# Two mixture-of-experts layers joined by a gated sequence-mixing stage

A Trainium2 kernel in raw Bass, and a series of changes to it. Each change is traced through the code, then its result is given.

Each of two layers normalizes 2048 tokens into `xn`, picks one expert per token, ranks the tokens of each expert by matmuls, and scatters their rows into `disp`. A loop over eight experts then loads 320 rows at a time, turns them by PE transposes, and runs two matmul chains around a Gelu, with fp32 values split into a high and a low part. The results are turned back and scattered into `x1` or `out`, and between the layers a stage with a convolution and a running sum updates `xt`. Each engine has its own instruction stream, and semaphores counted per layer order the streams. At run time `at_width` picks, from the counts in `taken`, how many token columns the matmuls of an expert cover.

## The inputs

The reference program's inputs, by name, type and shape:

~~~text
L0_attn_x: float32 [2, 1024, 512]
L0_attn_Wu: float32 [512, 512]
L0_attn_bu: float32 [512]
L0_attn_Wv: float32 [512, 512]
L0_attn_bv: float32 [512]
L0_attn_Wg1: float32 [128, 512]
L0_attn_bg1: float32 [128]
L0_attn_Wg2: float32 [512, 128]
L0_attn_bg2: float32 [512]
L0_attn_conv_w: float32 [512, 1, 3]
L0_attn_conv_b: float32 [512]
L0_ffn_gate_weight: float32 [8, 512]
L0_ffn_wi: float32 [8, 512, 2048]
L0_ffn_wo: float32 [8, 2048, 512]
~~~

## The kernel

This version passes the check below. Parts that the changes do not touch are left out, as marked.

~~~python
from contextlib import ExitStack
import concourse.bass as bass
from concourse import mybir
ALU = mybir.AluOpType
ACT = mybir.ActivationFunctionType
F32 = mybir.dt.float32
F32R = mybir.dt.float32r
BF16 = mybir.dt.bfloat16
I32 = mybir.dt.int32
AX_X = mybir.AxisListType.X
P = 128
BATCH, SEQ, D = 2, 1024, 512
T = BATCH * SEQ
TILES = T // P
DC = D // P
E, INTER = 8, 2048
CAP = 320
SLOTS = E * CAP
PARTS = [(0, 128), (128, 128), (256, 64)]
WIDTHS = (224, 256, 288, CAP)
GROUP = 4
GROUPS = TILES // GROUP
GT = GROUP * P
UNIT = 512
UNITS = INTER // UNIT
HALF = 256
STEPS = INTER // HALF
ICS = HALF // P
DH = D // 4
ROW = D + 4
W_COL, STD_COL, MEAN_COL, TOKEN_COL = range(D, ROW)
EPS = 1e-5
KB = 1024
GATE0, BU0, BV0, BG20, CB0, BG10, CW0, SMALL = 0, 32, 36, 40, 44, 48, 49, 64
def build_kernel(nc, x, wuT, wvT, wg1T, wg2T, small_in, wi, wo, out):
    x_tiles = x.rearrange("b (n p) d -> p (b n) d", p=P)
    out_tiles = out[0:T, :].rearrange("(n p) d -> p n d", p=P)
    disp = nc.dram_tensor("disp", [SLOTS + T, ROW], F32, kind="Internal").ap()
    x1 = nc.dram_tensor("x1", [T + SLOTS, D], F32, kind="Internal").ap()
    with ExitStack() as ctx:
        base = (nc.sbuf_base + 31) // 32 * 32
        top = [base]
        def at(name, shape, dt, offset):
            return nc.alloc_sbuf_tensor_at(name, shape, dt, offset=offset)
        def size(shape, dt):
            n = 2 if dt is BF16 else 4
            for s in shape[1:]:
                n *= s
            return (n + 31) // 32 * 32
        def put(name, shape, dt):
            t = at(name, shape, dt, top[0])
            top[0] += size(shape, dt)
            return t
        a_xt = top[0]
        xt = put("xt", [P, TILES, D], F32)
        a_xn = top[0]
        xn = put("xn", [P, TILES, ROW], F32)
        wu = [put(f"wu{k}", [P, DC, D], F32R) for k in "hl"]
        wv = [put(f"wv{k}", [P, DC, D], F32R) for k in "hl"]
        wg1 = [put(f"wg1{k}", [P, DC, DH], F32R) for k in "hl"]
        wg2 = [put(f"wg2{k}", [P, D], F32R) for k in "hl"]
        ident = put("ident", [P, P], F32)
        tri = put("tri", [P, P], BF16)
        ones = put("ones", [P, P], BF16)
        desc = put("desc", [P, E, GROUP], F32)
        slot0 = put("slot0", [P, E, GROUP], F32)
        spare = put("spare", [P, TILES], F32)
        small = put("small", [P, SMALL], F32)
        expo = put("expo", [P, TILES], F32)
        mv = put("mv", [P, TILES, 2], F32)
        var = put("var", [P, TILES], F32)
        rstd = put("rstd", [P, TILES], F32)
        neg_mean = put("neg_mean", [P, TILES], F32)
        shift = put("shift", [P, TILES], F32)
        to_row = put("to_row", [P, TILES], I32)
        taken = put("taken", [P, E], I32)
        slot_rows = put("slot_rows", [P, SLOTS // P], F32)
        res_row = put("res_row", [P, len(PARTS)], I32)
        slot_w = put("slot_w", [P, len(PARTS)], F32)
        carry = put("carry", [P, DC], F32)
        stats = put("stats", [P, GROUP, 6], F32)
        one_col = put("one_col", [P, 1], F32)
        shared = top[0]
        raw_wi = [put(f"raw_wi{k}", [P, DC, UNIT], F32) for k in range(2)]
        raw_wo = [put(f"raw_wo{k}", [P, DC, UNIT], F32) for k in range(2)]
# ... lines 86 to 89 left out
        a_gel = top[0]
        gel = put("gel", [P, 2, ICS, CAP], F32)
        hth = put("hth", [P, 2, ICS, CAP], F32R)
        htl = put("htl", [P, 2, ICS, CAP], F32R)
        dth = put("dth", [P, DC, CAP], F32R)
        dtl = put("dtl", [P, DC, CAP], F32R)
        dtok = put("dtok", [P, len(PARTS), ROW], F32)
        eoT = put("eoT", [P, DC, CAP], F32)
        ffn_top = top[0]
        top[0] = a_gel
        zeros = put("zeros", [P, SLOTS // P // 4 * TOKEN_COL], F32)
        xTt = put("xTt", [P, 2, DC, GT], F32)
        lgT = put("lgT", [E, GT], F32)
        each = [P, E, GROUP]
        lg = put("lg", each, F32)
        sel = put("sel", [P, 2, E, GROUP], F32)
        ohb = put("ohb", [P, 2, E, GROUP], BF16)
        r8 = put("r8", [P, 2, E, GROUP], F32)
        t4 = put("t4", [P, 2, 9, GROUP], F32)
        before = put("before", [P, GROUPS + 1, E], BF16)
        so_far = put("so_far", [P, E], F32)
        assert top[0] <= ffn_top
# ... lines 112 to 129 left out
        acc = [ctx.enter_context(nc.psum_tensor(f"acc{k}", [P, 512], F32)) for k in range(4)]
        psH = [ctx.enter_context(nc.psum_tensor(f"psH{k}", [P, 512], F32)) for k in range(2)]
        psT = [ctx.enter_context(nc.psum_tensor(f"psT{k}", [P, 512], F32)) for k in range(2)]
        ps_logitT = [acc[k][0:E, :] for k in (0, 1)]
        ps_logit = [acc[k][:, 0:GROUP * E] for k in (0, 1)]
        ps_rank = [acc[k][:, 0:GROUP * E] for k in (2, 3)]
        def sem(name):
            return ctx.enter_context(nc.semaphore(name))
        class Layer:
            def __init__(self, n):
                self.var_done = sem(f"var_done{n}")
                self.rstd_done = sem(f"rstd_done{n}")
                self.xn_done = sem(f"xn_done{n}")
                self.cols_done = sem(f"cols_done{n}")
                self.slots_set = sem(f"slots_set{n}")
# ... lines 145 to 226 left out
        HELD = [(0, psT[0]), (2, psH[1]), (1, psT[1])]
        RING = 1 + 3 * DC
        @block.sync
        def _(sp):
# ... lines 231 to 239 left out
            def load_wi(s, e, u, k):
                sp.dma_start(raw_wi[k][:, :, :],
                             wi[bass.ds(e, 1), :, u * UNIT:(u + 1) * UNIT]
                             .rearrange("a (c p) i -> p (a c) i", p=P)).then_inc(s.wi_in[k], 16)
            def load_wo(s, e, u, k):
                sp.dma_start(raw_wo[k][:, :, :],
                             wo[bass.ds(e, 1), u * UNIT:(u + 1) * UNIT, :]
                             .rearrange("a (c p) d -> p (a c) d", p=P)).then_inc(s.wo_in[k], 16)
            for n, s in enumerate(layers):
# ... lines 249 to 258 left out
                if n == 0:
                    sp.dma_start(x1[0:T, :], x.rearrange("b l d -> (b l) d")).then_inc(s.kept, 16)
                    sp.wait_ge(s.xn_done, GROUPS)
                    sp.dma_start(raw_u[0][:, :, :], wuT.rearrange("(c p) r -> p c r", p=P)).then_inc(w_raw_in, 16)
                    sp.dma_start(raw_u[1][:, :, :], wvT.rearrange("(c p) r -> p c r", p=P)).then_inc(w_raw_in, 16)
# ... lines 264 to 268 left out
                def ahead(e, k, s=s):
                    done = e * STEPS + 2 * (k + 1)
                    sp.wait_ge(s.wi_lo, done)
                    load_wi(s, e + (k + 2) // UNITS, (k + 2) % UNITS, k % 2)
                    sp.wait_ge(s.wo_lo, done)
                    load_wo(s, e + (k + 2) // UNITS, (k + 2) % UNITS, k % 2)
# ... lines 275 to 291 left out
        def _(pool):
            pool.memset(ident[:, :], 0.0).then_inc(pool_const, 1)
            pool.memset(tri[:, :], 1.0).then_inc(pool_const, 1)
            pool.memset(ones[:, :], 1.0).then_inc(pool_const, 1)
            pool.memset(expo[:, :], -0.5).then_inc(pool_const, 1)
            pool.wait_ge(pool_const, 4)
# ... lines 298 to 301 left out
            pool.iota(desc[:, :, :], [[-1, E], [0, GROUP]], base=E, channel_multiplier=0,
                      allow_small_or_imprecise_dtypes=True).then_inc(pool_const, 1)
            pool.iota(slot0[:, :, :], [[CAP, E], [0, GROUP]], base=-1, channel_multiplier=0,
                      allow_small_or_imprecise_dtypes=True).then_inc(pool_const, 1)
            pool.iota(spare[:, :], [[P, TILES]], base=SLOTS, channel_multiplier=1,
# ... lines 307 to 309 left out
            def power(g, var_sem, rstd_sem):
                pool.wait_ge(var_sem, g + 1)
                q = slice(g * GROUP, (g + 1) * GROUP)
                pool.tensor_tensor(rstd[:, q], var[:, q], expo[:, q], ALU.pow).then_inc(rstd_sem, 1)
                pool.wait_ge(rstd_sem, 2 * g + 1)
                pool.tensor_tensor(shift[:, q], neg_mean[:, q], rstd[:, q], ALU.mult).then_inc(rstd_sem, 1)
            def columns(g, s):
                pool.wait_ge(s.rstd_done, 2 * g + 2)
                q = slice(g * GROUP, (g + 1) * GROUP)
                pool.tensor_tensor(xn[:, q, STD_COL], var[:, q], rstd[:, q], ALU.mult).then_inc(s.cols_done, 1)
                pool.tensor_copy(xn[:, q, MEAN_COL], mv[:, q, 0]).then_inc(s.cols_done, 1)
            def scatter(g, s):
                pool.wait_ge(s.rows_done, g + 1)
                pool.wait_ge(s.xn_done, g + 1)
                pool.wait_ge(s.slots_set, 1)
                pool.wait_ge(s.rows_set, 16)
                pool.wait_ge(s.cols_done, 2 * g + 2)
                if s is layers[0] and g == 0:
                    pool.wait_ge(zero_out, 64)
                for t in range(g * GROUP, (g + 1) * GROUP):
                    pool.indirect_dma_start(disp[:, :], bass.IndirectOffsetOnAxis(ap=to_row[:, t:t + 1], axis=0),
                                            xn[:, t, :], None).then_inc(s.scattered, 16)
            def load_tokens(s, e):
                pool.dma_start(dtok[:, 0:2, :], disp[bass.ds(e * CAP, 256), :]
                               .rearrange("(c p) d -> p c d", p=P)).then_inc(s.dtok_in, 16)
                pool.dma_start(dtok[0:64, 2, :], disp[bass.ds(e * CAP + 256, 64), :]).then_inc(s.dtok_in, 16)
            def set_rows(s):
                pool.dma_start(disp[0:SLOTS, TOKEN_COL].rearrange("(p r) -> p r", p=P),
                               slot_rows[:, :], allow_slow_non_contiguous=True).then_inc(s.rows_set, 16)
            s0 = layers[0]
            for n, s in enumerate(layers):
# ... lines 341 to 348 left out
                if n == 0:
                    for g in range(GROUPS):
                        power(g, s.var_done, s.rstd_done)
                        columns(g, s)
                    for g in range(GROUPS):
                        scatter(g, s)
                else:
                    pool.wait_ge(n_var, 1)
                    for c in (0, SEQ + 1):
                        pool.memset(xT[:, :, c:c + 1], 0.0).then_inc(n_pad, 1)
                    power(0, n_var, n_rstd)
                    for g in range(GROUPS + 2):
                        if g + 1 < GROUPS:
                            power(g + 1, n_var, n_rstd)
                        if g >= 2:
                            power(g - 2, s.var_done, s.rstd_done)
                            columns(g - 2, s)
                    for g in range(GROUPS):
                        scatter(g, s)
                pool.wait_ge(s.taken_done, 1)
                pool.memset(dtok[64:P, 2, :], 0.0).then_inc(s.slots_set, 1)
                pool.wait_ge(s.slots_set, 2)
                pool.wait_ge(s.scattered, 16 * TILES)
                load_tokens(s, 0)
                pool.wait_ge(s.kept, 16 if n == 0 else 16 * GROUPS)
                target = (x1, out)[n]
                def expert(e, last, s=s, target=target):
                    pool.wait_ge(s.tokT_done, DC * e + DC)
                    pool.wait_ge(s.xr_done, 3 * e + 3)
                    pool.wait_ge(s.meta, 2 * e + 2)
                    load_tokens(s, 0 if last else e + 1)
                    for i, (k, bank) in enumerate(HELD):
                        m = PARTS[k][1]
                        pool.wait_ge(s.out_dve, 3 + 3 * e + i + 1)
                        pool.sem_inc(s.may_send, 1)
                        pool.indirect_dma_start(target[:, :],
                                                bass.IndirectOffsetOnAxis(ap=res_row[0:m, k:k + 1], axis=0),
                                                eotok[0:m, k, :], None).then_inc(s.res_out, 16)
                    pool.wait_ge(s.res_out, 48 * e + 48)
                    pool.sem_inc(s.eotok_free, 1)
                with pool.Fori(0, E - 1) as e:
                    expert(e, False)
                expert(E - 1, True)
        @block.scalar
        def _(act):
            copy = ACT.Copy
            for n, s in enumerate(layers):
                act.sem_inc(s.gelu_done, ICS)
                act.sem_inc(s.eoT_done, 1)
                def norm(g, rstd_sem, xn_sem, tiles=GROUP):
                    act.wait_ge(rstd_sem, 2 * (g + 1))
                    for t in range(g * GROUP, g * GROUP + tiles):
                        ins = act.activation(xn[:, t, 0:D], xt[:, t, :], ACT.Identity,
                                             bias=shift[:, t:t + 1], scale=rstd[:, t:t + 1])
                    ins.then_inc(xn_sem, 1)
                def copy_tokens(g, s=s):
                    for c in range(DC):
                        act.wait_ge(s.xT_done, DC * g + c + 1)
                        if c == 0 and g >= 2:
                            act.wait_ge(s.logits_done, g - 1)
                        act.activation(xTt[:, g % 2, c, :], psT[c % 2][:, :], copy).then_inc(s.xT_copied, 1)
                def exps(g, s=s):
                    act.wait_ge(s.diff_done, g + 1)
                    act.activation(sel[:, g % 2], sel[:, g % 2], ACT.Exp).then_inc(s.exp_done, 1)
                if n == 0:
                    norm(0, s.rstd_done, s.xn_done)
                for g in range(GROUPS):
                    if n == 0 and g + 1 < GROUPS:
                        norm(g + 1, s.rstd_done, s.xn_done)
                    copy_tokens(g)
                    if g >= 2:
                        exps(g - 2)
                exps(GROUPS - 2)
                exps(GROUPS - 1)
                act.preload_act_table(ACT.Gelu)
                def wi_split(e, step, s=s):
                    k = (step // 2) % 2
                    if step % 2 == 0:
                        act.wait_ge(s.wi_in[k], 32 * e + 16 * (step // 4 + 1))
                    act.wait_ge(s.h_ready, ICS * STEPS * e + ICS * (step + 1))
                    act.activation(wih[:, step % 2, :, :],
                                   raw_wi[k][:, :, (step % 2) * HALF:(step % 2 + 1) * HALF],
                                   copy).then_inc(s.wi_hi, 1)
                def wo_split(e, step, s=s):
                    k = (step // 2) % 2
                    if step % 2 == 0:
                        act.wait_ge(s.wo_in[k], 32 * e + 16 * (step // 4 + 1))
                    act.wait_ge(s.mm2_done, STEPS * e + step + 1)
                    act.activation(woh[:, step % 2, :, :],
                                   raw_wo[k][:, (step % 2) * ICS:(step % 2 + 1) * ICS, :],
                                   copy).then_inc(s.wo_hi, 1)
                def tokens(e, c, s=s):
                    act.wait_ge(s.tokT_done, DC * e + c + 1)
                    act.activation(dth[:, c, :], psT[c % 2][:, 0:CAP], copy).then_inc(s.dt_hi, 1)
                wi_split(0, 0)
                wi_split(0, 1)
                wo_split(0, 0)
                for c in range(DC):
                    tokens(0, c)
                def expert(e, last, s=s):
                    for step in range(STEPS):
                        act.wait_ge(s.ht_lo, STEPS * e + step + 1)
                        for j in range(ICS):
                            ic = ICS * step + j
                            act.wait_ge(s.h_ready, 2 * ICS + ICS * STEPS * e + ic + 1)
                            act.activation(gel[:, step % 2, j, :], psH[j][:, 0:CAP],
                                           ACT.Gelu).then_inc(s.gelu_done, 1)
                        if step == STEPS - 1:
                            tokens(e + 1, 0)
                            tokens(e + 1, 1)
                        if not last or step + 2 < STEPS:
                            wi_split(e, step + 2)
                        if step == STEPS - 1:
                            tokens(e + 1, 2)
                            tokens(e + 1, 3)
                        if not last or step + 1 < STEPS:
                            wo_split(e, step + 1)
                        if 1 <= step <= len(PARTS):
                            k = step - 1
                            m = PARTS[k][1]
                            act.wait_ge(s.out_dve, 3 + 3 * e)
                            act.wait_ge(s.dtok_in, 32 * e + 32)
                            act.activation(xr[0:m, k, :], dtok[0:m, k, 0:D], ACT.Identity,
                                           bias=dtok[0:m, k, MEAN_COL:MEAN_COL + 1],
                                           scale=dtok[0:m, k, STD_COL:STD_COL + 1]).then_inc(s.xr_done, 1)
                        if last and s is layers[0]:
                            k, c = divmod(step, DC)
                            if step == 0:
                                act.wait_ge(w_raw_in, 64)
                                act.activation(wg1[0][:, :, :], raw_g1[:, :, :], copy).then_inc(g_hi, 1)
                                act.activation(wg2[0][:, :], raw_g2[:, :], copy).then_inc(g_hi, 1)
                            act.activation((wu, wv)[k][0][:, c, :], raw_u[k][:, c, :], copy).then_inc(uv_hi, 1)
                    for c in range(DC):
                        act.wait_ge(s.acc_done, DC * e + c + 1)
                        act.activation(eoT[:, c, :], acc[c][:, 0:CAP], copy).then_inc(s.eoT_done, 1)
                with act.Fori(0, E - 1) as e:
                    expert(e, False)
# ... lines 486 to 489 left out
                def place(g):
                    return 1 + (g % 2) * GT
                def copy_xT(g):
                    if g == 2:
                        act.wait_ge(d_tap, 2 * DC)
                    if g == 3:
                        act.wait_ge(d_conv, 2 * DC)
                    for c in range(DC):
                        act.wait_ge(n_T, DC * g + c + 1)
                        act.activation(xT[:, c, place(g):place(g) + GT], psT[c % 2][:, :], copy).then_inc(n_xT, 1)
                def split_xT(g):
                    act.wait_ge(n_xT, DC * (g + 1))
                    if g >= 2:
                        act.wait_ge(p_ring, RING * (g - 1))
                    for c in range(DC):
                        act.activation(xTh[:, g % 2, c, :], xT[:, c, place(g):place(g) + GT],
                                       copy).then_inc(n_xTh, 1)
                def conv_mid(g):
                    if g >= 1:
                        act.wait_ge(p_conv, GROUP * g)
                    for c in range(DC):
                        act.activation(convT[:, c, :], xT[:, c, place(g):place(g) + GT], ACT.Identity,
                                       bias=small[:, CB0 + c:CB0 + c + 1],
                                       scale=small[:, CW0 + 3 * c + 1:CW0 + 3 * c + 2]).then_inc(a_conv, 1)
                def relu(g):
                    act.wait_ge(p_ring, RING * g + 1)
                    if g >= 1:
                        act.wait_ge(d_glob, DC * g)
                    act.activation(ug[:, :], acc[(RING * g) % 4][:, :], ACT.Relu,
                                   bias=small[:, BG10:BG10 + 1]).then_inc(a_h, 1)
                def glob_hi(i):
                    g, c = divmod(i, DC)
                    act.wait_ge(d_glob, i + 1)
                    if g >= 2:
                        act.wait_ge(p_uv, GROUP * (g - 1))
                    act.activation(glh[:, g % 2, c, :], vg[c % 2][:, :], copy).then_inc(a_glh, 1)
                norm(0, n_rstd, n_xn, GROUP // 2)
                copy_xT(0)
                split_xT(0)
                relu(0)
                for g in range(GROUPS):
                    for c in range(DC):
                        i = DC * g + c
                        u = RING * g + 1 + 3 * c
                        if c == 3 and g + 1 < GROUPS:
                            copy_xT(g + 1)
                        act.wait_ge(p_ring, u + 1)
# ... lines 537 to 542 left out
                        if c == 1:
                            conv_mid(g)
                        if c == 2 and g + 1 < GROUPS:
                            norm(g + 1, n_rstd, n_xn)
                    if g + 1 < GROUPS:
                        split_xT(g + 1)
                        relu(g + 1)
                    glob_hi(DC * g + DC - 1)
                    if g >= 2:
                        norm(g - 2, nxt.rstd_done, nxt.xn_done)
                for g in range(GROUPS - 2, GROUPS):
                    norm(g, nxt.rstd_done, nxt.xn_done)
        @block.vector
        def _(dve):
            seq = [0]
            def then(ins):
                ins.then_inc(dve_seq, 1)
                seq[0] += 1
            def settle():
                dve.wait_ge(dve_seq, seq[0])
            def lo(out, full, hi):
                return dve.tensor_tensor(out, full, hi.bitcast(F32), ALU.subtract)
            def moments(g, var_sem, loaded):
                q = slice(g * GROUP, (g + 1) * GROUP)
                for j in range(GROUP):
                    if loaded and (j == 0 or loaded[j] is not loaded[j - 1]):
                        dve.wait_ge(loaded[j], 16)
                    then(dve.bn_stats(stats[:, j, :], xt[:, g * GROUP + j, :]))
# ... lines 571 to 578 left out
            def over(a, k):
                return t4[:, a, k:k + 1, :].to_broadcast(each)
            def choose(g, s):
                a = g % 2
                dve.wait_ge(s.logits_done, g + 1)
                dve.tensor_copy(lgT[:, :], ps_logitT[a]).then_inc(s.lgT_copied, 1)
                dve.wait_ge(s.lg_turned, g + 1)
                dve.tensor_copy(lg[:, :, :], ps_logit[a].rearrange("p (t e) -> p e t", e=E)
                                ).then_inc(s.lg_copied, 1)
                dve.wait_ge(s.lg_copied, g + 1)
# ... lines 589 to 604 left out
                settle()
                dve.tensor_copy(before[:, g + 1, :], so_far[:, :]).then_inc(s.before_done, 1)
            def rows(g, s):
                a = g % 2
# ... lines 609 to 617 left out
                then(dve.reciprocal(t4[:, a, 3, :], t4[:, a, 2, :]))
                then(dve.tensor_scalar(t4[:, a, 6, :], t4[:, a, 4, :], float(CAP), None, ALU.is_le))
                then(dve.tensor_tensor(t4[:, a, 7, :], t4[:, a, 4, :], t4[:, a, 5, :], ALU.add))
                settle()
# ... lines 622 to 628 left out
            def all_taken(s):
                dve.wait_ge(s.rank_done, GROUPS + 1)
                dve.tensor_copy(taken[:, :], ps_logit[0][:, 0:E]).then_inc(s.taken_done, 1)
            def start_count(s):
                then(dve.memset(so_far[:, :], 0.0))
                dve.memset(before[:, 0, :], 0.0).then_inc(s.before_done, 1)
            dve.memset(zeros[:, :], 0.0).then_inc(dve_const, 1)
            for bank in (*acc, *psH):
                then(dve.memset(bank[:, :], 0.0))
            then(dve.memset(one_col[:, :], 1.0))
            for n, s in enumerate(layers):
# ... lines 640 to 646 left out
                for g in range(GROUPS):
                    if n == 0 and g + 2 < GROUPS:
                        moments(g + 2, s.var_done, [x_in[g + 2]] * GROUP)
                    choose(g, s)
# ... lines 651 to 654 left out
                def wi_split(e, step, s=s):
                    k = (step // 2) % 2
                    dve.wait_ge(s.wi_hi, STEPS * e + step + 1)
                    lo(wil[:, step % 2, :, :], raw_wi[k][:, :, (step % 2) * HALF:(step % 2 + 1) * HALF],
                       wih[:, step % 2, :, :]).then_inc(s.wi_lo, 1)
                def wo_split(e, step, s=s):
                    k = (step // 2) % 2
                    dve.wait_ge(s.wo_hi, STEPS * e + step + 1)
                    lo(wol[:, step % 2, :, :], raw_wo[k][:, (step % 2) * ICS:(step % 2 + 1) * ICS, :],
                       woh[:, step % 2, :, :]).then_inc(s.wo_lo, 1)
                def tokens(e, c, s=s):
                    dve.wait_ge(s.dt_hi, DC * e + c + 1)
                    lo(dtl[:, c, :], psT[c % 2][:, 0:CAP], dth[:, c, :]).then_inc(s.dt_lo, 1)
                wi_split(0, 0)
                wi_split(0, 1)
# ... lines 670 to 672 left out
                def expert(e, last, s=s):
                    for step in range(STEPS):
# ... lines 675 to 690 left out
                        if step == 2:
# ... lines 692 to 694 left out
                            dve.tensor_copy(res_row[:, :], dtok[:, :, TOKEN_COL]).then_inc(s.meta, 1)
                        if last and s is layers[0]:
                            k, c = divmod(step, DC)
                            if step == 0:
# ... lines 699 to 718 left out
                def place(g):
                    return 1 + (g % 2) * GT
                def xT_lo(g):
                    for c in range(DC):
                        dve.wait_ge(n_xTh, DC * g + c + 1)
                        if c == 0 and g >= 2:
                            dve.wait_ge(p_ring, RING * (g - 1))
                        lo(xTl[:, g % 2, c, :], xT[:, c, place(g):place(g) + GT],
                           xTh[:, g % 2, c, :]).then_inc(n_xTl, 1)
                def split_h(g):
                    dve.wait_ge(a_h, g + 1)
                    dve.tensor_copy(hh[:, :], ug[:, :]).then_inc(d_hh, 1)
                    dve.wait_ge(d_hh, g + 1)
                    lo(hl[:, :], ug[:, :], hh[:, :]).then_inc(d_hl, 1)
                def glob_lo(i):
                    g, c = divmod(i, DC)
                    dve.wait_ge(a_glh, i + 1)
                    lo(gll[:, g % 2, c, :], vg[c % 2][:, :], glh[:, g % 2, c, :]).then_inc(d_gll, 1)
                def chain(g, c):
# ... lines 738 to 750 left out
                    start = 0.0 if g % 2 == 0 else carry[:, c:c + 1]
                    then(dve.tensor_tensor_scan(ug[:, :], one_col[:, :].to_broadcast([P, GT]), ug[:, :],
                                                start, ALU.mult, ALU.add))
                    dve.wait_ge(p_ring, u + 3)
# ... lines 755 to 774 left out
                def add_conv(g):
                    for w in range(GROUP * g, GROUP * (g + 1)):
                        dve.wait_ge(p_conv, w + 1)
                        dve.tensor_tensor(xt[:, w, :], psT[w % 2][:, :], xt[:, w, :], ALU.add).then_inc(d_addc, 1)
                def add_uv(w):
                    dve.wait_ge(p_uv, w + 1)
                    dve.wait_ge(d_addc, w + 1)
                    dve.tensor_tensor(xt[:, w, :], psH[w % 2][:, :], xt[:, w, :], ALU.add).then_inc(d_addu, 1)
                def next_moments(g):
                    dve.wait_ge(d_addu, GROUP * (g + 1))
                    moments(g, nxt.var_done, None)
# ... lines 786 to 793 left out
                for g in range(GROUPS):
                    more = g + 1 < GROUPS
                    for c in range(DC):
# ... lines 797 to 802 left out
                        elif g >= 1:
                            add_uv(GROUP * (g - 1) + c - 1)
                        if c == 1 and more:
                            moments(g + 1, n_var, [x1_in[g]] * GROUP)
                        if c == 2:
                            tap(g, 0)
                            if g >= 2:
                                next_moments(g - 2)
                        if c == 3:
                            if more:
                                xT_lo(g + 1)
                                split_h(g + 1)
                            tap(g, 2)
                glob_lo(DC * GROUPS - 1)
                add_uv(GROUP * (GROUPS - 2) + 3)
                next_moments(GROUPS - 2)
                add_conv(GROUPS - 1)
                for j in range(GROUP):
                    add_uv(GROUP * (GROUPS - 1) + j)
                next_moments(GROUPS - 1)
        @block.tensor
        def _(pe):
            def product(out, lhs, rhs, first, last):
                (lh, ll), (rh, rl) = lhs, rhs
                pe.matmul(out, lh, rh, start=first, stop=False)
                pe.matmul(out, lh, rl, start=False, stop=False)
                return pe.matmul(out, ll, rh, start=False, stop=last)
            pe.wait_ge(pool_const, 10)
            for n, s in enumerate(layers):
                pe.sem_inc(s.h_ready, 2 * ICS)
                pe.sem_inc(s.mm2_done, 2)
                def turn(g, s=s):
                    pe.wait_ge(s.xn_done, g + 1)
                    for c in range(DC):
                        i = DC * g + c
                        if i >= 2:
                            pe.wait_ge(s.xT_copied, i - 1)
                        for j in range(GROUP):
                            ins = pe.transpose(psT[c % 2][:, j * P:(j + 1) * P],
                                               xn[:, GROUP * g + j, c * P:(c + 1) * P], ident[:, :])
                        ins.then_inc(s.xT_done, 1)
                def logits(g, s=s):
                    pe.wait_ge(s.xT_copied, DC * g + DC)
                    if g == 0:
                        pe.wait_ge(small_loaded, 16)
                    if g >= 2:
                        pe.wait_ge(s.lg_copied, g - 1)
                    for c in range(DC):
                        ins = pe.matmul(ps_logitT[g % 2], small[:, GATE0 + c * E:GATE0 + (c + 1) * E],
                                        xTt[:, g % 2, c, :], start=(c == 0), stop=(c == DC - 1))
                    ins.then_inc(s.logits_done, 1)
                def logits_by_tokens(g, s=s):
                    pe.wait_ge(s.lgT_copied, g + 1)
                    for j in range(GROUP):
                        ins = pe.transpose(ps_logit[g % 2][:, j * E:(j + 1) * E], lgT[:, j * P:(j + 1) * P],
                                           ident[0:E, 0:E])
                    ins.then_inc(s.lg_turned, 1)
                def ranks(g, s=s):
                    a = g % 2
                    out = ps_rank[a].rearrange("p (e t) -> p e t", e=E)
                    pe.wait_ge(s.oh_done, g + 1)
                    pe.wait_ge(s.before_done, g + 1)
                    if g >= 2:
                        pe.wait_ge(s.rank_used, g - 1)
                    pe.matmul(out, tri[:, :], ohb[:, a], start=True, stop=False)
                    for k in range(1, GROUP):
                        pe.matmul(out[:, :, k:], ones[:, :], ohb[:, a, :, 0:GROUP - k], start=False, stop=False)
                    pe.matmul(out, ones[:, :], before[:, g, :].unsqueeze(2).to_broadcast(each),
                              start=False, stop=True).then_inc(s.rank_done, 1)
                turn(0)
                for g in range(GROUPS):
                    logits(g)
                    if g + 1 < GROUPS:
                        turn(g + 1)
                    logits_by_tokens(g)
                    if g >= 1:
                        ranks(g - 1)
                ranks(GROUPS - 1)
                pe.wait_ge(s.before_done, GROUPS + 1)
                pe.wait_ge(s.lg_copied, GROUPS)
                pe.matmul(ps_logit[0][:, 0:E], ones[:, :], before[:, GROUPS, :],
                          start=True, stop=True).then_inc(s.rank_done, 1)
                def turn_tokens(e, c, s=s):
                    pe.wait_ge(s.dtok_in, 32 * e + 32)
                    if c >= 2:
                        pe.wait_ge(s.dt_lo, DC * e + c - 1)
                    for k, (q, m) in enumerate(PARTS):
                        ins = pe.transpose(psT[c % 2][:, q:q + m], dtok[0:m, k, c * P:(c + 1) * P], ident[0:m, 0:m])
                    ins.then_inc(s.tokT_done, 1)
                def mm1(e, step, w, s=s):
                    k = step % 2
                    pe.wait_ge(s.wi_lo, STEPS * e + step + 1)
                    for j in range(ICS):
                        ic = ICS * step + j
                        if step > 0:
                            pe.wait_ge(s.gelu_done, ICS * STEPS * e + ic + 1)
                        if ic == 1:
                            pe.wait_ge(s.out_dve, 3 * e + 2)
                        for c in range(DC):
                            i = slice(j * P, (j + 1) * P)
                            ins = product(psH[j][:, 0:w], (wih[:, k, c, i], wil[:, k, c, i]),
                                          (dth[:, c, 0:w], dtl[:, c, 0:w]), c == 0, c == DC - 1)
                        ins.then_inc(s.h_ready, 1)
                def mm2(e, step, w, s=s):
                    k = step % 2
                    pe.wait_ge(s.wo_lo, STEPS * e + step + 1)
                    pe.wait_ge(s.ht_lo, 2 + STEPS * e + step + 1)
                    for c in range(DC):
                        for j in range(ICS):
                            d = slice(c * P, (c + 1) * P)
                            ins = product(acc[c][:, 0:w], (woh[:, k, j, d], wol[:, k, j, d]),
                                          (hth[:, k, j, 0:w], htl[:, k, j, 0:w]),
                                          step == 0 and j == 0, step == STEPS - 1 and j == ICS - 1)
                        if step == STEPS - 1 and c < DC - 1:
                            ins.then_inc(s.acc_done, 1)
                    return ins
                def turn_out(e, s=s):
                    pe.wait_ge(s.dt_lo, DC * (e + 1) + DC)
                    for c in range(DC):
                        pe.wait_ge(s.eoT_done, 1 + DC * e + c + 1)
                        for i, (k, bank) in enumerate(HELD):
                            q, m = PARTS[k]
                            ins = pe.transpose(bank[0:m, c * P:(c + 1) * P], eoT[:, c, q:q + m], ident[:, :])
                            if c == 0 and i == 0:
                                ins.then_inc(s.mm2_done, 1)
                            if c == DC - 1:
                                ins.then_inc(s.outT_done, 1)
                for c in range(DC):
                    turn_tokens(0, c)
                def expert(e, w):
                    mm1(e, 0, w)
                    for step in range(1, STEPS):
                        mm1(e, step, w)
                        if step == STEPS - 1:
                            turn_tokens(e + 1, 0)
                            turn_tokens(e + 1, 1)
                        mm2(e, step - 1, w).then_inc(s.mm2_done, 1)
                    turn_tokens(e + 1, 2)
                    turn_tokens(e + 1, 3)
                    mm2(e, STEPS - 1, w).then_inc(s.acc_done, 1)
                    turn_out(e)
                def at_width(e, tokens, widths):
                    if len(widths) == 1:
                        expert(e, widths[0])
                        return
                    with pe.If(tokens < widths[0] + 1):
                        expert(e, widths[0])
                    with pe.Else():
                        at_width(e, tokens, widths[1:])
                pe.wait_ge(s.taken_done, 1)
                pe.wait_ge(s.dt_lo, DC)
                with pe.Fori(0, E) as e:
                    at_width(e, pe.value_load(taken[0:1, bass.ds(e, 1)]), WIDTHS)
                if n == 1:
                    break
# ... lines 958 to 970 left out
                def turn_bank(freed_by, value):
                    k = len(turned)
                    if k >= 2:
                        pe.wait_ge(*turned[k - 2])
                    turned.append((freed_by, value))
                    return psT[k % 2]
                def turn_group(g):
                    pe.wait_ge(n_xn, g + 1)
                    if g == 0:
                        pe.wait_ge(n_xn0, 1)
                    for c in range(DC):
                        to = turn_bank(n_xT, DC * g + c + 1)
                        for j in range(GROUP):
                            ins = pe.transpose(to[:, j * P:(j + 1) * P],
                                               xn[:, GROUP * g + j, c * P:(c + 1) * P], ident[:, :])
                        ins.then_inc(n_T, 1)
                def turn_conv(g):
                    pe.wait_ge(d_conv, DC * (g + 1))
                    for j in range(GROUP):
                        to = turn_bank(d_addc, GROUP * g + j + 1)
                        for c in range(DC):
                            ins = pe.transpose(to[:, c * P:(c + 1) * P], convT[:, c, j * P:(j + 1) * P],
                                               ident[:, :])
                        ins.then_inc(p_conv, 1)
# ... lines 995 to 1006 left out
                def hidden(g):
                    a = g % 2
                    pe.wait_ge(n_xTl, DC * (g + 1))
                    to = bank()
                    for c in range(DC):
                        ins = product(to, (wg1[0][:, c, :], wg1[1][:, c, :]), (xTh[:, a, c, :], xTl[:, a, c, :]),
                                      c == 0, c == DC - 1)
                    ins.then_inc(p_ring, 1)
                def projection(g, w, c):
                    a = g % 2
                    to = bank()
                    r = slice(c * P, (c + 1) * P)
                    for k in range(DC):
                        ins = product(to, (w[0][:, k, r], w[1][:, k, r]), (xTh[:, a, k, :], xTl[:, a, k, :]),
                                      k == 0, k == DC - 1)
                    ins.then_inc(p_ring, 1)
# ... lines 1023 to 1026 left out
                for g in range(GROUPS):
                    for c in range(DC):
# ... lines 1029 to 1035 left out
                        if g >= 1:
                            if c == 0:
                                turn_conv(g - 1)
                            times_wu(g - 1, c)
                        if c == 2 and g + 1 < GROUPS:
                            turn_group(g + 1)
                    if g + 1 < GROUPS:
# ... lines 1043 to 1046 left out
def kernel(L0_attn_x, L0_attn_Wu, L0_attn_bu, L0_attn_Wv, L0_attn_bv, L0_attn_Wg1, L0_attn_bg1, L0_attn_Wg2,
# ... lines 1048 to 1051 left out
    def cols(v):
        v = np.asarray(v).reshape(np.shape(v)[0] // P, P, -1)
        return v.transpose(1, 0, 2).reshape(P, -1)
# ... lines 1055 to 1074 left out
    for name, a in arrays.items():
        a = np.ascontiguousarray(a)
        sent[f"in_{name}"] = a
        args.append(nc.dram_tensor(f"in_{name}", a.shape, mybir.dt.from_np(a.dtype), kind="ExternalInput").ap())
    out = nc.dram_tensor("out_x", (T + SLOTS, D), F32, kind="ExternalOutput").ap()
# ... lines 1080 to 1082 left out
~~~

## The check

Each version is built for the chip and then run in the instruction-level simulator with its race detector on. The run must end, and the outputs must be finite and agree with the reference within bounds. A version can fail by a data race (a PSUM bank conflict among them), a semaphore race, a deadlock, NaN or inf, wrong values, a read of memory that it has not written, or a refusal by the build. The simulator fills memory that was never written with NaN and refuses most reads of bytes that still belong to an earlier tile.

## Change 1, to the kernel above

~~~diff
--- before.py
+++ after.py
@@ -17,7 +17,7 @@
 CAP = 320
 SLOTS = E * CAP
 PARTS = [(0, 128), (128, 128), (256, 64)]
-WIDTHS = (224, 256, 288, CAP)
+WIDTHS = (*range(208, CAP, 16), CAP)
 GROUP = 4
 GROUPS = TILES // GROUP
 GT = GROUP * P
~~~

The change replaces the four entries of `WIDTHS` with eight, running from 208 to `CAP` in steps of 16, so `at_width` nests more branches around `expert`. Two things are to be checked: whether the branch taken always has a `w` no smaller than the expert's count in `taken`, and whether columns of `psH` and `acc` from `w` to `CAP` hold finite values that reach no token's result.

`taken` is copied from the product of `ones` and `before[:, GROUPS, :]`, the counts over all four groups, and the tensor engine waits for `taken_done` before `value_load`. `pe.If(tokens < widths[0] + 1)` admits a count up to `widths[0]`. The widths rise 208, 224, 240, 256, 272, 288, 304, 320, and the last list calls `expert(e, widths[0])` with no test. An expert owns 320 rows of `disp`, so the chosen `w` covers every row in use.

The scalar engine reads `psH[j][:, 0:CAP]` and `acc[c][:, 0:CAP]`, while the matmuls write `0:w`. The vector engine first sets all six banks to 0.0. The Trainium skill's page "PSUM — Partial Sum Buffer" says a starting matmul clears bits, not data, so the other columns keep zeros or earlier finite results.

`mm2` reads only `0:w` of `hth` and `htl`, and both products sum over partitions, never across columns. A stale `acc` column becomes only its own row in `turn_out`, a slot without a token, whose `TOKEN_COL` comes from `set_rows`.

Verdict: it passes the check.

Result: the version passed the check.

## Change 2, to the kernel above

~~~diff
--- before.py
+++ after.py
@@ -17,7 +17,7 @@
 CAP = 320
 SLOTS = E * CAP
 PARTS = [(0, 128), (128, 128), (256, 64)]
-WIDTHS = (224, 256, 288, CAP)
+WIDTHS = (208, *range(224, CAP, 16), CAP)
 GROUP = 4
 GROUPS = TILES // GROUP
 GT = GROUP * P
~~~

The change gives `WIDTHS` eight entries, 208 and then 224 to `CAP` in steps of 16, where it had four, so `at_width` emits eight copies of `expert`. Two things are to be checked: whether all copies make the same waits and increments on semaphores such as `h_ready`, `mm2_done` and `acc_done`, and whether `mm1` and `mm2` at each `w` cover every token counted in `taken`.

Each level of `at_width` calls `expert(e, widths[0])` in its `If` or goes on in its `Else`, so one of eight copies runs per expert. In `expert`, `w` appears only as the column slice `0:w` in `mm1` and `mm2`. A copy adds 8 x 2 = 16 to `h_ready`, and 7 plus the one in `turn_out` to `mm2_done`. It adds 3 + 1 to `acc_done`, 4 to `tokT_done` and 3 to `outT_done`. The scalar engine's waits step by the same `ICS * STEPS`, `STEPS` and `DC` per expert, so they hold for any branch.

`ranks` counts chosen tokens on top of `before[:, g, :]`, and `slot0` starts each expert at `CAP * e - 1`, so n tokens fill the first n columns. `taken` is read after `taken_done`, and the test `tokens < widths[0] + 1` accepts n only up to that width.

The widths are 208, 224, 240, 256, 272, 288, 304, 320, and 320 needs no test. Since an expert has 320 rows in `disp`, `dth[:, c, 0:w]` and `hth[:, k, j, 0:w]` contain every token that holds a slot.

Verdict: it passes the check.

Result: the version passed the check.

## Change 3, to the kernel above

~~~diff
--- before.py
+++ after.py
@@ -867,7 +867,7 @@
                     pe.matmul(out, tri[:, :], ohb[:, a], start=True, stop=False)
                     for k in range(1, GROUP):
                         pe.matmul(out[:, :, k:], ones[:, :], ohb[:, a, :, 0:GROUP - k], start=False, stop=False)
-                    pe.matmul(out, ones[:, :], before[:, g, :].unsqueeze(2).to_broadcast(each),
+                    pe.matmul(out, ones[:, :], before[:, a, :].unsqueeze(2).to_broadcast(each),
                               start=False, stop=True).then_inc(s.rank_done, 1)
                 turn(0)
                 for g in range(GROUPS):
~~~

The change makes the last matmul of `ranks` read row `a`, which is `g % 2`, of `before` where it read row `g`. Two things are to be checked: whether row `a` holds the counts of all groups ahead of `g` for every `g`, and whether the wait on `before_done` for `g + 1` orders the vector engine's write of the row read before that matmul.

`choose(g, s)` writes running counts to `before[:, g + 1, :]`, and row 0 is zero. For groups 0 and 1 the row `a` equals `g`. For group 2 it is row 0, so the counts of groups 0 and 1 are missing; for group 3 it is row 1, which holds group 0 alone. Ranks in group 2 therefore start again from 1.

`before_done` gets one from `start_count` and one from each `choose`, so `g + 1` means rows 0 to `g` are written. Row `a` is never above `g`, so this read is ordered.

What breaks is `scatter`. Tiles 0 and 8 each open a rank sequence at 1, and an expert present in both gives the same `disp` row through `slot0`. The scatter of tile 8 is issued without a wait on `scattered`; that wait, for `16 * TILES`, stands behind all sixteen. The Trainium skill's page "DMA: Bandwidth & Descriptors" says that a later transfer on one queue may finish before an earlier one's write. Two unordered writes hit one row, ahead of any expert's use of the lost tokens.

Verdict: it fails with a data race.

Result: the version failed with a data race.

~~~text
RaceCondition: Single-core race (core 0)
WRITE(disp) without proper synchronization with prior op WRITE(disp) that updates scattered0 to 16, but this WRITE only waited on scattered0 >= 0. Both are SDMA packets (numbered per (queue, engine) ring, over the whole run, in the order their producers registered them): prior is packet #1 on SWDGE queue 0 (qPoolDynamic) engine 0; current is packet #9 on SWDGE queue 0 (qPoolDynamic) engine 0: same ring (engine 0), but no packet from #1 up to (not including) #9 carries DMB or WB, and a bit on the later packet itself orders nothing before it. Remedy: DMB or WB on the earlier packet (or one betwe [cut]
[cut]
~~~
